# Global attention, then six layers of windowed attention and feed-forward

A Trainium2 kernel in raw Bass, and a series of changes to it. Each change is traced through the code, then its result is given.

After a global attention stage, the kernel runs `DEPTH` = 6 layers over `SEQS` = 4 sequences; each layer and sequence is one body `g`, split into two halves `n = 2 * g + a` of four head pairs. PE projects each pair into `ring[0]`, builds scores in `ring[1]` and `ring[2]`, and passes value tiles, squared norms, turned maxima and probability sums through the single bank `N_BANK`. DVE rotates queries and keys and takes maxima, ACT squares, exponentiates and empties banks, Pool finishes the rotation, splits weights and scales outputs, and SP issues loads and the broadcasts through DRAM. While half `n` is attended, half `n + 1` is projected and the feed-forward steps of earlier bodies are interleaved. Order between engines comes only from counting semaphores, with waits computed from `g`, `n` and the pair index.

## The inputs

The reference program's inputs, by name, type and shape:

~~~text
L0_attn_x: float32 [4, 512, 128]
L0_attn_W_kqv: float32 [128, 384]
L0_attn_m: float32 [16, 1, 1]
L0_ffn_Wqkv: float32 [6, 128, 3072]
L0_ffn_q_scale: float32 [6, 64]
L0_ffn_k_scale: float32 [6, 64]
L0_ffn_Wo: float32 [6, 1024, 128]
L0_ffn_ln_g: float32 [6, 128]
L0_ffn_ln_b: float32 [6, 128]
L0_ffn_W1: float32 [6, 128, 682]
L0_ffn_b1: float32 [6, 682]
L0_ffn_W2: float32 [6, 341, 128]
L0_ffn_b2: float32 [6, 128]
~~~

## The kernel

This version passes the check below. Parts that the changes do not touch are left out, as marked.

~~~python
from contextlib import ExitStack
import numpy as np
import concourse.bass as bass
from concourse import mybir
F32 = mybir.dt.float32
F32R = mybir.dt.float32r
BF16 = mybir.dt.bfloat16
ALU = mybir.AluOpType
ACT = mybir.ActivationFunctionType
AX_X = mybir.AxisListType.X
P = 128
SEQS, TOK, D = 4, 512, 128
CHUNKS = TOK // P
HEADS = 16
GLOBAL_DIM = D // HEADS
GROUP = 4
SLOT = P // GROUP
MAX_ROW = 3 * GLOBAL_DIM + 4
GROUPS = SEQS * GROUP
STEPS = 2 * CHUNKS
WARM_BURST = 10
WARM_STEP = 1
DEPTH = 6
DIM_HEAD = 64
INNER = HEADS * DIM_HEAD
PAIRS = INNER // P
WINDOW = 32
BLOCKS = TOK // WINDOW
QK_SCALE = 8.0
FFN = int(D * 4 * 2 / 3)
FFN_TILES = [(j * P, min(P, FFN - j * P)) for j in range(-(-FFN // P))]
NF = len(FFN_TILES)
BODIES = DEPTH * SEQS
HALVES = 2 * BODIES
LN_EPS = 1e-5
MASKED = -1e30
NORM_SHIFT = 20
NORM_CAP = 1e12
LN_EXP = "natural_log_exp_and_others"
MAX_ROWS = 64
SWAP = [i + 1 - 2 * (i % 2) for i in range(SLOT)]
# ... lines 42 to 58 left out
def shape_constants():
# ... lines 60 to 81 left out
    strips = [np.tile(a.reshape(GROUP, SLOT, P).transpose(1, 0, 2).reshape(SLOT, -1), (GROUP, 1))
# ... lines 83 to 107 left out
LOW_Q, LOW_K, SIGN_Q, SIGN_K, M_HI_Q, M_LO_Q, M_HI_K, M_LO_K, C_EPS, C_TINY, C_SHIFT, C_ZERO = range(12)
def build_program(nc, x, w_kqv, m, w_qkv, q_scale, k_scale, w_o, ln_g, ln_b, w_1, b_1, w_2, b_2,
                  rotary, masks, blocks, wide, out):
    with ExitStack() as ctx:
        def sb(name, shape, dt=F32):
            return ctx.enter_context(nc.sbuf_tensor(name, shape, dt))
        def sem(name):
            return ctx.enter_context(nc.semaphore(name))
        ring = [ctx.enter_context(nc.psum_tensor(f"ring{i}", [P, 2, 512], F32)) for i in range(3)]
        bank = [ring[i // 2][:, i % 2, :] for i in range(6)]
        bank += [ctx.enter_context(nc.psum_tensor(f"bank{i}", [P, 512], F32))[:, :] for i in (6, 7)]
        MASKS = 2 * P + P + TOK + 4 * P
# ... lines 120 to 125 left out
        SQUARES = 2 * P + 2 * SLOT
# ... lines 127 to 131 left out
        def const(i, rows=P):
            return wide_sb[0:rows, SQUARES + 2 * TOK + i:SQUARES + 2 * TOK + i + 1]
# ... lines 134 to 200 left out
        x_rows = nc.dram_tensor("x_rows", (P, SEQS * TOK), F32, kind="Internal").ap()
        r_rows = nc.dram_tensor("r_rows", (2, 8, TOK), F32, kind="Internal").ap()
        inv_rows = nc.dram_tensor("inv_rows", (2, 2 * 8, TOK // 2), F32, kind="Internal").ap()
# ... lines 204 to 248 left out
        a_ot = sem("g_group_turned")
        a_inv = sem("g_sums_inverted")
        a_oe = sem("g_heads_normed")
        a_x1 = sem("g_x_residual")
        a_yt = sem("g_y_turned")
        a_state = sem("g_state_ready")
        s_xr = [sem(f"x_shift{i}_loaded") for i in range(2)]
        s_xc = sem("x_shift_high")
        s_xs = sem("xs_ready")
        s_p = sem("qk_projected")
        s_sq = sem("qk_squared")
        s_sw = sem("halves_swapped")
        s_sin = sem("swapped_times_sin")
        s_cos = sem("qk_times_cos")
        s_rot = sem("qk_rotated")
        s_n2 = sem("norm2")
        s_ln = sem("norm_ln")
        s_r = sem("rnorm")
        s_rd = sem("rnorm_stored")
        s_rb = [sem(f"rnorm{i}_spread") for i in range(2)]
        s_fin = sem("qk_final")
        s_v = sem("v_projected")
        s_ve = sem("v_out")
        s_cp = sem("qk_out")
        s_s = sem("rounded_scores")
        s_mx = sem("max_ready")
        s_tm = sem("max_turned")
        s_nm = sem("max_rows_ready")
        s_st = sem("turned_scores")
        s_e = sem("probs_ready")
        s_sm = sem("sums_ready")
        s_lns = sem("sums_ln")
# ... lines 281 to 306 left out
        O_BANK, TURN_BANK = bank[6], bank[7]
# ... lines 308 to 315 left out
        RING = ring_order()
        PLACE = {step: at for at, step in enumerate(RING)}
# ... lines 318 to 329 left out
        TURNS = turn_order()
        NORMS = [x for x in TURNS if x[0] in "xy"]
        def ring_pair(phase, g, i):
            return ring[PLACE[phase, g, i] % 3]
        F_BANK, N_BANK = bank[6], bank[7]
        HALF = D // 2
        def some(value):
            return not (isinstance(value, int) and value <= 0)
        def queries(j, e):
            return min(2 * WINDOW, TOK - WINDOW * j)
        block = ctx.enter_context(nc.Block())
        @block.sync
        def _(sp):
# ... lines 343 to 352 left out
            def load_pair(l, pair):
                sp.dma_start(w_raw[:, pair % 2, :, :],
                             w_qkv[l, :, :].rearrange("d (t n) -> d t n", t=3)[:, 0:2, pair * P:(pair + 1) * P]
                             ).then_inc(s_raw[pair % 2], 16)
            def load_values(l, a):
                at = 2 * INNER + a * INNER // 2
                sp.dma_start(wv_sb[:, 4 * a:4 * a + 4, :],
                             w_qkv[l, :, at:at + INNER // 2].rearrange("d (p n) -> d p n", p=4)).then_inc(s_wv, 16)
            def load_tables(l, par):
                sp.dma_start(tab_sb[:, par * 4 * TOK:(par + 1) * 4 * TOK], rotary.rearrange("p i t -> p (i t)")
                             ).then_inc(s_traw, 16)
            def load_wo(l):
                sp.dma_start(wo_sb[:], w_o[l, :, :].rearrange("(a p) n -> p a n", p=P)).then_inc(s_wo, 16)
            def load_w1(l, par):
                sp.dma_start(tab_sb[:, par * 4 * TOK:par * 4 * TOK + 2 * FFN], w_1[l, :, :]).then_inc(s_w1, 16)
            def load_w2(l):
                sp.dma_start(w2_sb[:, 0:NF - 1, :], w_2[l, 0:(NF - 1) * P, :].rearrange("(a p) n -> p a n", p=P)
                             ).then_inc(s_w2, 16)
                sp.dma_start(w2_sb[0:FFN_TILES[-1][1], NF - 1, :], w_2[l, (NF - 1) * P:FFN, :]).then_inc(s_w2, 16)
            def shifted_input(g, s):
                if some(g - 1):
                    sp.wait_ge(s_v, PAIRS * (g - 1))
                    sp.wait_ge(s_xs, g - 1)
                sp.wait_ge(f_x, 1 if g < SEQS else g - 2)
                at = s * TOK
                sp.dma_start(x_shift[0:HALF, s % 2, :], state[0:HALF, at:at + TOK]).then_inc(s_xr[g % 2], 16)
                sp.dma_start(x_shift[HALF:P, s % 2, 1:TOK], state[HALF:P, at:at + TOK - 1]).then_inc(s_xr[g % 2], 16)
            def store_norms(c, k):
                sp.wait_ge(s_r, c + 1)
                if some(c - 1):
                    sp.wait_ge(s_rb[k], 32 * (c // 2))
                sp.dma_start(r_rows[k, :, :], r_norm[0:P:SLOT // 2, :]).then_inc(s_rd, 16)
            def spread_norms(c, k):
                if some(c - 1):
                    sp.wait_ge(s_fin, c - 1)
                sp.wait_ge(s_rd, 16 * (c + 1))
                for h in range(2):
                    sp.dma_start(r_all[DIM_HEAD * h:DIM_HEAD * (h + 1), k, :, :],
                                 r_rows[k, h:8:2, :].partition_broadcast(DIM_HEAD)).then_inc(s_rb[k], 16)
            def store_inverses(n, a):
                sp.wait_ge(s_inv, n + 1)
                if some(n - 1):
                    sp.wait_ge(s_ib, 32 * (n - 1))
                sp.dma_start(inv_rows[a, :, :], inv_sums[0:P:8, :]).then_inc(s_id, 16)
            def spread_inverses(n, a):
# ... lines 398 to 400 left out
                for h in range(2):
                    sp.dma_start(inv_all[DIM_HEAD * h:DIM_HEAD * (h + 1), :, :, :].rearrange("p a b t -> p (a b) t"),
                                 inv_rows[a, 8 * h:8 * h + 8, :].partition_broadcast(DIM_HEAD)).then_inc(s_ib, 16)
            def body(l, s, par, first, last):
                g = SEQS * l + s
                l_next = l + 1 if s == SEQS - 1 and not last else None
                for a in range(2):
                    n = 2 * g + a
                    nxt = not (last and s == SEQS - 1 and a == 1)
                    if l_next is not None:
                        sp.wait_ge(s_v, 8 * SEQS * l + 28 + 4 * a)
                        load_values(l_next, a)
                        for i in range(2):
                            sp.wait_ge(s_w, PAIRS * l_next + 4 * a + i - 1)
                            load_pair(l_next, 4 * a + i)
                    if nxt:
                        store_norms(2 * n + 2, 0)
                        spread_norms(2 * n + 2, 0)
                    if a == 1 and g + 2 < BODIES:
                        shifted_input(g + 2, (s + 2) % SEQS)
                    if s == 0 and not first and a == 1:
                        sp.wait_ge(f_wo, SEQS * l)
                        load_wo(l)
                    if s == 1 and not first and a == 0:
                        sp.wait_ge(s_rot, 8 * SEQS * l)
                        load_w1(l, 1 - par)
                    if s == 1 and not first and a == 1:
                        sp.wait_ge(f_w2, SEQS * l)
                        load_w2(l)
                    if s == 1 and not last and a == 1:
                        sp.wait_ge(s_w1s, l + 1)
                        load_tables(l + 1, 1 - par)
                    if l_next is not None:
                        for i in range(2, 4):
                            sp.wait_ge(s_w, PAIRS * l_next + 4 * a + i - 1)
                            load_pair(l_next, 4 * a + i)
                    if nxt:
                        store_norms(2 * n + 3, 1)
                        spread_norms(2 * n + 3, 1)
                    store_inverses(n, a)
                    spread_inverses(n, a)
            def layer(l, par, first=False, last=False):
                for s in range(SEQS):
                    body(l, s, par, first, last)
# ... lines 445 to 451 left out
            with nc.allow_non_contiguous_dma("per-feature parameters, once"):
                for i, src in enumerate((q_scale, k_scale)):
                    cols = src.rearrange("l d -> d l")
                    for h in range(2):
                        base = h * DIM_HEAD
                        for a in range(2):
                            for k in range(2):
                                b = a if k == 0 else 1 - a
                                sp.dma_start(scales[base + b:base + DIM_HEAD - 1 + b:2, 2 * k + i, :],
                                             cols[a * DIM_HEAD // 2:(a + 1) * DIM_HEAD // 2, :]).then_inc(s_par, 16)
                for i, src in enumerate((ln_g, ln_b, b_2)):
                    sp.dma_start(vecs[:, i, :], src.rearrange("l d -> d l")).then_inc(s_par, 16)
# ... lines 464 to 490 left out
        PARAM_LOADS = 16 + 3 + 2 * NF
        CONST_LOADS = 4 + 4
        @block.gpsimd
        def _(pool):
            pool.memset(m_col[:], 0.0).then_inc(s_zero, 1)
            def split_pair(l, pair):
                pool.wait_ge(s_raw[pair % 2], 16 * (PAIRS // 2 * l + pair // 2 + 1))
                hi, lo = w_hi[:, :, pair, :], w_lo[:, :, pair, :]
                raw = w_raw[:, pair % 2, :, :].rearrange("p t (h a j) -> p t h a j", h=2, a=2)
                hi, lo = (part.rearrange("p t (h j a) -> p t h a j", h=2, a=2) for part in (hi, lo))
                for a in range(2):
                    one = pool.tensor_tensor(hi[:, :, :, a, :], raw[:, :, :, a, :],
                                             zero.unsqueeze(2).unsqueeze(3).to_broadcast([P, 2, 2, DIM_HEAD // 2]), ALU.add)
                one.then_inc(p_hi, 1)
                pool.wait_ge(p_hi, PAIRS * l + pair + 1)
                for a in range(2):
                    one = pool.tensor_tensor(lo[:, :, :, a, :], raw[:, :, :, a, :], hi[:, :, :, a, :].bitcast(F32),
                                             ALU.subtract)
                one.then_inc(s_w, 1)
            def add(m, par, i):
                l = m // (PAIRS * SEQS)
                sin = tab_sb[:, (l % 2) * 4 * TOK + 2 * TOK:(l % 2) * 4 * TOK + 4 * TOK].rearrange("p (i t) -> p i t", i=2)
                part, dst = swapped[m % 2][:], rot[:, par, i, :, :]
                if m % (PAIRS * SEQS) == 0:
                    pool.wait_ge(s_tab, l + 1)
                pool.wait_ge(s_sq, m + 1)
                pool.tensor_tensor(part, part, sin, ALU.mult).then_inc(s_sin, 1)
                pool.wait_ge(s_sin, m + 1)
                pool.wait_ge(s_cos, m + 1)
                pool.tensor_tensor(dst, dst, part, ALU.add).then_inc(s_rot, 1)
            def scale_out(n, g, a):
                pool.wait_ge(s_ib, 32 * (n + 1))
                pool.wait_ge(s_oe, 2 * n + 2)
                for u in range(2):
                    dst = o_feat[:, 4 * a + 2 * u:4 * a + 2 * u + 2, :].rearrange("p g (q t) -> p g q t", q=2)
                    pool.tensor_tensor(dst, dst, inv_all[:, :, 2 * u:2 * u + 2, :].rearrange("p q g t -> p g q t"),
                                       ALU.mult).then_inc(s_nrm, 1)
            def shifted_parts(g, s):
                raw, hi, lo = x_shift[:, s % 2, :], xs_parts[:, 2 * (s % 2), :], xs_parts[:, 2 * (s % 2) + 1, :]
                pool.wait_ge(s_xr[g % 2], 32 * (g // 2 + 1))
                if some(g - 1):
                    pool.wait_ge(s_p, PAIRS * (g - 1))
                pool.tensor_tensor(hi, raw, zero.to_broadcast([P, TOK]), ALU.add).then_inc(s_xc, 1)
                pool.wait_ge(s_xc, g + 1)
                pool.tensor_tensor(lo, raw, hi.bitcast(F32), ALU.subtract).then_inc(s_xs, 1)
            def split_w1(l, par):
                pool.wait_ge(s_w1, 16 * (l + 1))
                if some(l):
                    pool.wait_ge(f_h, 2 * NF * SEQS * l)
                raw = tab_sb[:, par * 4 * TOK:par * 4 * TOK + 2 * FFN]
                pool.tensor_tensor(w1_hi[:], raw, zero.to_broadcast([P, 2 * FFN]), ALU.add).then_inc(p_w1, 1)
                pool.wait_ge(p_w1, l + 1)
                pool.tensor_tensor(w1_lo[:], raw, w1_hi[:].bitcast(F32), ALU.subtract).then_inc(s_w1s, 1)
            def scale_tables(l, par):
                pool.wait_ge(s_traw, 16 * (l + 1))
                tables = tab_sb[:, par * 4 * TOK:(par + 1) * 4 * TOK].rearrange("p (i t) -> p i t", i=4)
                for k in range(4):
                    one = pool.tensor_tensor(tables[:, k, :], tables[:, k, :],
                                             scales[:, k, bass.ds(l, 1)].to_broadcast([P, TOK]), ALU.mult)
                one.then_inc(s_tab, 1)
            def body(l, s, par, first, last):
                g = SEQS * l + s
                for a in range(2):
                    n = 2 * g + a
                    nxt = not (last and s == SEQS - 1 and a == 1)
                    if a == 0 and not (last and s == SEQS - 1):
                        shifted_parts(g + 1, (s + 1) % SEQS)
                    for i in range(4):
                        if nxt:
                            add(4 * n + 4 + i, 1 - a, i)
                        if s == SEQS - 1 and not last:
                            pool.wait_ge(s_p, PAIRS * g + 4 * a + i + 1)
                            split_pair(l + 1, 4 * a + i)
                        if i == 0 and not (first and s == 0 and a == 0):
                            scale_out(n - 1, g, 1 - a)
                        if s == 1 and a == 1 and i == 0:
                            split_w1(l, 1 - par)
                        if s == 2 and a == 1 and i == 0 and not last:
                            scale_tables(l + 1, 1 - par)
            pool.wait_ge(s_const, 16 * CONST_LOADS)
            def split_group(g, k):
# ... lines 572 to 575 left out
                pool.tensor_tensor(qa[:, g % GROUP, :] if k == 0 else ka[g % GROUP], part_hi[:], scaled[:], ALU.add
                                   ).then_inc(a_qk, 1)
            for pair in range(PAIRS):
                split_pair(0, pair)
            pool.wait_ge(s_par, 16 * PARAM_LOADS)
# ... lines 581 to 586 left out
            for i in range(4):
                add(i, 0, i)
            def layer(l, par, first=False, last=False):
                for s in range(SEQS):
                    body(l, s, par, first, last)
# ... lines 592 to 597 left out
        def _(pe):
            def three(dst, lhs, rhs, stop=True):
                (lh, ll), (rh, rl) = lhs, rhs
                pe.matmul(dst, lh, rh, start=True, stop=False)
                pe.matmul(dst, lh, rl, start=False, stop=False)
                return pe.matmul(dst, ll, rh, start=False, stop=True)
# ... lines 604 to 627 left out
            def keep_warm(count):
                for _ in range(count):
                    pe.matmul(TURN_BANK[:], eye16, warm16, start=True, stop=True)
# ... lines 631 to 747 left out
            def project(g, a, par, i):
                m = 8 * g + 4 * a + i
                pair = 4 * a + i
                pe.wait_ge(s_w, PAIRS * (g // SEQS) + pair + 1)
                if pair == 0:
                    pe.wait_ge(s_xs, g + 1)
                if some(m):
                    pe.wait_ge(s_cos, m)
                xs = (xs_parts[:, 2 * par, :], xs_parts[:, 2 * par + 1, :])
                for k in range(2):
                    mm = three(bank[k][:], (w_hi[:, k, pair, :], w_lo[:, k, pair, :]), xs)
                mm.then_inc(s_p, 1)
            def norm2(n, c):
                pe.wait_ge(s_sq, 4 * n + 2 * c + 2)
                if n == 0:
                    pe.wait_ge(s_ve, 2 * c + 2)
                elif c == 0:
                    pe.wait_ge(s_nm, n)
                else:
                    pe.wait_ge(s_ve, 4 * n + 3)
                for t in range(4):
                    mm = pe.matmul(N_BANK[SLOT * t:SLOT * (t + 1), :], in_head, sq[:, t // 2, t % 2, :],
                                   start=True, stop=True)
                mm.then_inc(s_n2, 1)
            def value_tile(g, a, par, t):
                n = 2 * g + a
                if t == 0:
                    pe.wait_ge(s_wv, 16 * (2 * (g // SEQS) + a + 1))
                    if isinstance(n, int) and n == 1:
                        pe.wait_ge(s_ln, 2)
                    elif some(n - 1):
                        pe.wait_ge(s_lns, n - 1)
                elif t == 1:
                    pe.wait_ge(s_ve, 4 * n + 1)
                elif t == 2:
                    pe.wait_ge(s_ln, 2 * n + 1)
                elif n == 0:
                    pe.wait_ge(s_ve, 3)
                else:
                    pe.wait_ge(s_ln, 2 * n + 2)
                for j in range(4):
                    for pair in range(GROUP):
                        at = WINDOW * (4 * t + j)
                        mm = pe.matmul(N_BANK[SLOT * pair:SLOT * (pair + 1), j * P:(j + 1) * P],
                                       x_shift[:, par, at:at + WINDOW], wv_sb[:, 4 * a + pair, :], start=True, stop=True)
                mm.then_inc(s_v, 1)
            def max_scores(n, a, u):
                if u == 0:
                    pe.wait_ge(s_fin, 2 * n + 2)
                if some(n):
                    pe.wait_ge(s_oe, 2 * n - 1 + u)
                dst = ring[1 + u]
                for h in range(2):
                    pe.matmul(dst[:, h, :], eye16, query_mask.unsqueeze(1).to_broadcast([P, 2, 2 * P]),
                              start=True, stop=False, skip_group_check=True)
                for pair in range(2):
                    for i in range(CHUNKS):
                        for c in range(4):
                            for h in range(2):
                                rows = slice(DIM_HEAD * h, DIM_HEAD * (h + 1))
                                w = 4 * i + c
                                skip = WINDOW if w == 0 else 0
                                at = pair * 2 * P + i * 2 * WINDOW
                                q0, k0 = 2 * WINDOW * w + 1, 2 * WINDOW * (w - 1) + 1 + 2 * skip
                                mm = pe.matmul(dst[SLOT * c:SLOT * (c + 1), h, at + skip:at + 2 * WINDOW],
                                               rot16[rows, a, 2 * u + pair, 0, q0:q0 + 2 * WINDOW - 1:2],
                                               rot16[rows, a, 2 * u + pair, 1, k0:k0 + 2 * (2 * WINDOW - skip) - 1:2],
                                               start=False, stop=(pair == 1 and i == CHUNKS - 1), skip_group_check=True)
                mm.then_inc(s_s, 1)
            def turn_max(n, last):
                pe.wait_ge(s_mx, 2 * n + 2)
                if not last:
                    pe.wait_ge(s_ve, 4 * n + 6)
                else:
                    pe.wait_ge(s_lns, n)
                for i in range(CHUNKS):
                    mm = pe.matmul(N_BANK[MAX_ROWS:MAX_ROWS + 8, i * P:(i + 1) * P],
                                   neg_max[:, i:i + 29:CHUNKS], eye16, start=True, stop=True)
                mm.then_inc(s_tm, 1)
            def turned_scores(n, a, e):
                if e == 0:
                    pe.wait_ge(s_nm, n + 1)
                dst = ring[1 + e]
                for h in range(2):
                    pe.matmul(dst[:, h, :], pick[e][h], key_rows[0:MAX_ROWS + 8, :], start=True, stop=False,
                              skip_group_check=True)
                for j in range(e, BLOCKS, 2):
                    at, wide_ = WINDOW * j, queries(j, e)
                    for pair in range(GROUP):
                        for h in range(2):
                            rows = slice(DIM_HEAD * h, DIM_HEAD * (h + 1))
                            mm = pe.matmul(dst[SLOT * pair:SLOT * (pair + 1), h, at:at + wide_],
                                           rot[rows, a, pair, 1, at:at + WINDOW], rot[rows, a, pair, 0, at:at + wide_],
                                           start=False, stop=(j + 2 >= BLOCKS), skip_group_check=True)
                mm.then_inc(s_st, 1)
            def sum_probs(n, last):
                pe.wait_ge(s_e, 2 * n + 2)
                if not last:
                    pe.wait_ge(s_ve, 4 * n + 8)
                else:
                    pe.wait_ge(s_nm, n + 1)
                for e in range(2):
                    for t in range(4):
                        q = (t % 2) * TOK // 2
                        mm = pe.matmul(N_BANK[SLOT * t:SLOT * (t + 1), 0:TOK // 2], in_pair,
                                       probs[:, e, t // 2, q:q + TOK // 2], start=(e == 0), stop=(e == 1))
                mm.then_inc(s_sm, 1)
            def attend_local(n, a, e):
                if e == 0:
                    pe.wait_ge(s_ve, 4 * (n + 1))
                for j in range(e, BLOCKS, 2):
                    at, wide_ = WINDOW * j, queries(j, e)
                    for pair in range(GROUP):
                        for h in range(2):
                            keys = slice(SLOT * pair, SLOT * (pair + 1))
                            col = P * j + DIM_HEAD * h
                            mm = pe.matmul(bank[2 + pair][DIM_HEAD * h:DIM_HEAD * (h + 1), at:at + wide_],
                                           v_sb[keys, a, col:col + DIM_HEAD], probs[keys, e, h, at:at + wide_],
                                           start=(e == 0 and j == 0), stop=(e == 1 and j == BLOCKS - 1),
                                           skip_group_check=True)
                if e == 1:
                    mm.then_inc(s_o, 1)
            def ffn_parts(f):
# ... lines 871 to 883 left out
                def mean():
                    pe.wait_ge(f_sh, f + 1)
                    pe.matmul(F_BANK[:], mean_w, x_sh, start=True, stop=True).then_inc(f_mean, 1)
                def var():
                    pe.wait_ge(f_sq, f + 1)
                    pe.matmul(F_BANK[:], mean_w, sq_f, start=True, stop=True).then_inc(f_var, 1)
# ... lines 890 to 910 left out
            def nothing():
                pass
            def body(g, par, new=True, old=True, last=False):
                mine = ffn_parts(g - 1) if new else {}
                late = ffn_parts(g - 2) if old else {}
                for a in range(2):
                    n = 2 * g + a
                    end = last and a == 1
                    gn, an, parn = (g, 1, par) if a == 0 else (g + 1, 0, 1 - par)
                    def step(first, second):
                        (late.get(first, nothing) if a == 0 else mine.get(second, nothing))()
                    if not end:
                        project(gn, an, parn, 0)
                        value_tile(gn, an, parn, 0)
                    step("v0", "mean")
                    max_scores(n, a, 0)
                    if not end:
                        project(gn, an, parn, 1)
                    max_scores(n, a, 1)
                    if not end:
                        value_tile(gn, an, parn, 1)
                    step("", "var")
                    if not end:
                        project(gn, an, parn, 2)
                    turn_max(n, end)
                    step("v1", "")
                    turned_scores(n, a, 0)
                    step("v2", "")
                    if not end:
                        norm2(n + 1, 0)
                        project(gn, an, parn, 3)
                        value_tile(gn, an, parn, 2)
                    turned_scores(n, a, 1)
                    if not end:
                        norm2(n + 1, 1)
                    step("down", "g0")
                    if not end:
                        value_tile(gn, an, parn, 3)
                    if a == 0:
                        mine.get("wo0", nothing)()
                    else:
                        mine.get("g1", nothing)()
                    sum_probs(n, end)
                    attend_local(n, a, 0)
                    if a == 0:
                        mine.get("wo1", nothing)()
                    else:
                        mine.get("g2", nothing)()
                    attend_local(n, a, 1)
            pe.wait_ge(a_state, SEQS)
            project(0, 0, 0, 0)
            value_tile(0, 0, 0, 0)
            project(0, 0, 0, 1)
            value_tile(0, 0, 0, 1)
            norm2(0, 0)
            project(0, 0, 0, 2)
            value_tile(0, 0, 0, 2)
            project(0, 0, 0, 3)
            value_tile(0, 0, 0, 3)
            norm2(0, 1)
            body(0, 0, new=False, old=False)
            body(1, 1, old=False)
# ... lines 973 to 990 left out
        def _(act):
# ... lines 992 to 997 left out
            def turned_x_out(s):
                act.wait_ge(a_xt, s + 1)
                act.activation(xn_t[s % 2][:], TURN_BANK[:], ACT.Copy).then_inc(a_xte, 1)
            def state_out(s):
                act.wait_ge(a_yt, s + 1)
                act.activation(state[:, s * TOK:(s + 1) * TOK], TURN_BANK[:], ACT.Copy).then_inc(a_state, 1)
            def values_out(s):
                act.wait_ge(a_v, s + 1)
# ... lines 1006 to 1062 left out
                    rstd_of("x", s + 1)
                if grp == 1 and s > 0:
                    rstd_of("y", s - 1)
            state_out(SEQS - 1)
            def squares(n, i):
                m = 4 * n + i
                act.wait_ge(s_sw, m + 1)
                if some(2 * n + i // 2):
                    act.wait_ge(s_n2, 2 * n + i // 2)
                act.activation(sq[:, i % 2, :, :], swapped[m % 2][:], ACT.Square).then_inc(s_sq, 1)
            def rnorm(c):
                act.wait_ge(s_n2, c + 1)
                if some(c):
                    act.wait_ge(s_rd, 16 * c)
                else:
                    act.wait_ge(s_xst, 16)
                act.activation(r_norm[:], N_BANK[:], ACT.Ln, bias=const(C_TINY), scale=float(2 ** NORM_SHIFT)
                               ).then_inc(s_ln, 1)
                act.wait_ge(s_ln, c + 1)
                act.activation(r_norm[:], r_norm[:], ACT.Exp, bias=const(C_SHIFT), scale=-0.5).then_inc(s_r, 1)
            def value_out(n, a, t):
                act.wait_ge(s_v, 4 * n + t + 1)
                if t == 0 and some(n - 1):
                    act.wait_ge(s_o, n - 1)
                act.activation(v_sb[:, a, t * TOK:(t + 1) * TOK], N_BANK[:], ACT.Copy).then_inc(s_ve, 1)
            def max_rows(n):
                act.wait_ge(s_tm, n + 1)
                if some(n):
                    act.wait_ge(s_st, 2 * n)
                act.activation(key_rows[MAX_ROWS:MAX_ROWS + 8, :], N_BANK[MAX_ROWS:MAX_ROWS + 8, :], ACT.Copy
                               ).then_inc(s_nm, 1)
            def exps(n, e):
                act.wait_ge(s_st, 2 * n + e + 1)
                if e == 0 and some(n):
                    act.wait_ge(s_o, n)
                act.activation(probs[:, e, :, :], ring[1 + e][:], ACT.Exp).then_inc(s_e, 1)
            def invert_sums(n):
                act.wait_ge(s_sm, n + 1)
                if some(n):
                    act.wait_ge(s_id, 16 * n)
                act.activation(inv_sums[:], N_BANK[:, 0:TOK // 2], ACT.Ln).then_inc(s_lns, 1)
                act.wait_ge(s_lns, n + 1)
                act.activation(inv_sums[:], inv_sums[:], ACT.Exp, scale=-1.0).then_inc(s_inv, 1)
            def ffn_parts(f):
                l = f // SEQS
                def square_f():
                    act.wait_ge(f_cen, f + 1)
                    act.activation(sq_f, x_cen, ACT.Square).then_inc(f_sq, 1)
                def rstd_f_():
                    act.wait_ge(f_var, f + 1)
# ... lines 1113 to 1135 left out
            def nothing():
                pass
            def body(g, new=True, old=True, first=False, last=False):
                mine = ffn_parts(g - 1) if new else {}
                late = ffn_parts(g - 2) if old else {}
                for a in range(2):
                    n = 2 * g + a
                    end = last and a == 1
                    def step(first_, second):
                        (late.get(first_, nothing) if a == 0 else mine.get(second, nothing))()
                    if not (first and a == 0):
                        attended_out(n - 1, g, 1 - a, 0)
                        attended_out(n - 1, g, 1 - a, 1)
                    if not end:
                        squares(n + 1, 0)
                        value_out(n + 1, 1 - a, 0)
                    step("gelu", "square")
                    if not end:
                        squares(n + 1, 1)
                        value_out(n + 1, 1 - a, 1)
                    step("", "rstd")
                    max_rows(n)
                    if not end:
                        squares(n + 1, 2)
                    exps(n, 0)
                    if not end:
                        rnorm(2 * n + 2)
                        squares(n + 1, 3)
                        value_out(n + 1, 1 - a, 2)
                    exps(n, 1)
                    if not end:
                        rnorm(2 * n + 3)
                    step("", "g0")
                    if not end:
                        value_out(n + 1, 1 - a, 3)
                    step("", "g1")
                    invert_sums(n)
                    step("", "g2")
            for i in range(4):
                squares(0, i)
                value_out(0, 0, i)
                if i % 2 == 1:
                    rnorm(i // 2)
            body(0, new=False, old=False, first=True)
            body(1, old=False)
            for g in range(2, BODIES - 1):
# ... lines 1182 to 1186 left out
            late["gelu"]()
            for key in ("square", "rstd", "g0", "g1", "g2", "gelu"):
                mine[key]()
        @block.vector
        def _(dve):
# ... lines 1192 to 1213 left out
            for i, (hi_row, lo_row) in enumerate(((M_HI_Q, M_LO_Q), (M_HI_K, M_LO_K))):
                dve.tensor_scalar(m_cols[:, 4 * i:4 * i + 4], m_lo, const(lo_row), None, ALU.mult).then_inc(v0, 1)
                k += 1
                dve.wait_ge(v0, k)
                dve.scalar_tensor_tensor(out=m_cols[:, 4 * i:4 * i + 4], in0=m_round[:].bitcast(F32),
                                         scalar=const(hi_row), in1=m_cols[:, 4 * i:4 * i + 4],
                                         op0=ALU.mult, op1=ALU.add).then_inc(v0, 1)
                k += 1
                dve.wait_ge(v0, k)
# ... lines 1223 to 1259 left out
            def heads_out(g):
# ... lines 1261 to 1266 left out
                dve.tensor_tensor(o_glob.rearrange("p c (h d) -> p c h d", h=HEADS)[:, :, heads, :],
                                  turned[:, :, :, 0:GLOBAL_DIM],
                                  g_inv[:].unsqueeze(3).to_broadcast([P, CHUNKS, GROUP, GLOBAL_DIM]),
                                  ALU.mult).then_inc(a_oe, 1)
            def add_residual(s):
                dve.wait_ge(a_oe, GROUP * (s + 1))
                xs_ = x_tok[:, s * CHUNKS:(s + 1) * CHUNKS, :]
                dve.tensor_tensor(xs_, xs_, o_glob, ALU.add).then_inc(a_x1, 1)
# ... lines 1275 to 1303 left out
            def rope(g, a, i):
                n = 2 * g + a
                m = 4 * n + i
                l = g // SEQS
                if a == 0 and i == 0:
                    dve.wait_ge(s_tab, l + 1)
                dve.wait_ge(s_p, m + 1)
                if some(m - 1):
                    dve.wait_ge(s_rot, m - 1)
                at = (l % 2) * 4 * TOK
                both = ring[0][:].rearrange("p a t -> p (a t)")
                dve.stream_shuffle(swapped[m % 2][:].rearrange("p a t -> p (a t)"), both, SWAP).then_inc(s_sw, 1)
                if i == 0 and some(n - 1):
                    dve.wait_ge(s_st, 2 * n - 2)
                dve.tensor_tensor(rot[:, a, i, :, :].rearrange("p a t -> p (a t)"), both,
                                  tab_sb[:, at:at + 2 * TOK], ALU.mult).then_inc(s_cos, 1)
            def final(n, a, c):
                dve.wait_ge(s_rb[c], 32 * (n + 1))
                dve.wait_ge(s_rot, 4 * n + 2 * c + 2)
                dst = rot[:, a, 2 * c:2 * c + 2, :, :].rearrange("p g i t -> p (g i) t")
                dve.scalar_tensor_tensor(out=dst, in0=r_all[:, c, :, :], scalar=NORM_CAP, in1=dst, op0=ALU.min, op1=ALU.mult
                                         ).then_inc(s_fin, 1)
            def maxima(n, u):
                if u == 0 and some(n):
                    dve.wait_ge(s_tm, n)
                dve.wait_ge(s_s, 2 * n + u + 1)
                dve.tensor_reduce(neg_max[:, 16 * u:16 * (u + 1)],
                                  ring[1 + u][:].rearrange("p h (g k) -> p (h g) k", k=2 * WINDOW),
                                  AX_X, ALU.max, negate=True).then_inc(s_mx, 1)
            def ffn_parts(f):
                l = f // SEQS
                at = (f % SEQS) * TOK
                def mid():
                    dve.wait_ge(f_wo, f + 1)
                    dve.tensor_tensor(x_mid[:], F_BANK[:], state[:, bass.ds(at, TOK)], ALU.add).then_inc(f_mid, 1)
                    dve.memset(x_sh[HALF:P, 0:1], 0.0)
                    dve.wait_ge(f_mid, f + 1)
                    dve.tensor_copy(x_sh[0:HALF, :], x_mid[0:HALF, :])
                    dve.tensor_copy(x_sh[HALF:P, 1:TOK], x_mid[HALF:P, 0:TOK - 1]).then_inc(f_sh, 1)
                def centre():
                    dve.wait_ge(f_mean, f + 1)
                    dve.tensor_tensor(x_cen, x_sh, F_BANK[:], ALU.subtract).then_inc(f_cen, 1)
                def norm():
                    dve.wait_ge(f_rstd, f + 1)
                    shift = vecs[:, 1, bass.ds(l, 1)]
                    dve.scalar_tensor_tensor(out=y_f, in0=x_cen, scalar=vecs[:, 0, bass.ds(l, 1)],
                                             in1=rstd_f, op0=ALU.mult, op1=ALU.mult).then_inc(f_y, 1)
                    dve.wait_ge(f_y, f + 1)
                    dve.tensor_scalar(y_hi, y_f, shift, None, ALU.add).then_inc(f_yhi, 1)
# ... lines 1353 to 1355 left out
                def product(j):
                    def run():
# ... lines 1358 to 1361 left out
                        dve.scalar_tensor_tensor(out=gates[0:n, j, :], in0=F_BANK[0:n, :],
                                                 scalar=b1_sb[0:n, NF + j, bass.ds(l, 1)], in1=gates[0:n, j, :],
                                                 op0=ALU.add, op1=ALU.mult).then_inc(f_he, 1)
                    return run
                def residual():
# ... lines 1367 to 1372 left out
            def nothing():
                pass
            def body(g, new=True, old=True, last=False):
                mine = ffn_parts(g - 1) if new else {}
                late = ffn_parts(g - 2) if old else {}
                for a in range(2):
                    n = 2 * g + a
                    end = last and a == 1
                    gn, an = (g, 1) if a == 0 else (g + 1, 0)
                    def step(first, second):
                        (late.get(first, nothing) if a == 0 else mine.get(second, nothing))()
                    final(n, a, 1)
                    if not end:
                        rope(gn, an, 0)
                    step("", "centre")
                    maxima(n, 0)
                    if not end:
                        rope(gn, an, 1)
                    maxima(n, 1)
                    step("p0", "")
                    if not end:
                        rope(gn, an, 2)
                    step("p1", "norm")
                    step("p2", "")
                    if not end:
                        rope(gn, an, 3)
                    step("residual", "")
                    if not end:
                        final(n + 1, 1 - a, 0)
                    if a == 0:
                        mine.get("mid", nothing)()
            dve.wait_ge(s_par, 16 * PARAM_LOADS)
            dve.wait_ge(a_state, SEQS)
            dve.wait_ge(s_xst, 16)
            dve.memset(x_shift[HALF:P, :, 0:1], 0.0).then_inc(f_x, 1)
            for i in range(4):
                rope(0, 0, i)
            final(0, 0, 0)
            body(0, new=False, old=False)
            body(1, old=False)
            for g in range(2, BODIES - 1):
                body(g)
            body(BODIES - 1, last=True)
            late, mine = ffn_parts(BODIES - 2), ffn_parts(BODIES - 1)
# ... lines 1417 to 1426 left out
_INS = ['L0_attn_x', 'L0_attn_W_kqv', 'L0_attn_m', 'L0_ffn_Wqkv', 'L0_ffn_q_scale', 'L0_ffn_k_scale', 'L0_ffn_Wo',
        'L0_ffn_ln_g', 'L0_ffn_ln_b', 'L0_ffn_W1', 'L0_ffn_b1', 'L0_ffn_W2', 'L0_ffn_b2']
def kernel(**inputs):
# ... lines 1430 to 1436 left out
    for name, a in host:
        arrays[f"in_{name}"] = a
        args.append(nc.dram_tensor(f"in_{name}", a.shape, mybir.dt.from_np(a.dtype), kind="ExternalInput").ap())
    out = nc.dram_tensor("out_0", (SEQS, TOK, D), F32, kind="ExternalOutput").ap()
# ... lines 1441 to 1444 left out
~~~

## The check

Each version is built for the chip and then run in the instruction-level simulator with its race detector on. The run must end, and the outputs must be finite and agree with the reference within bounds. A version can fail by a data race (a PSUM bank conflict among them), a semaphore race, a deadlock, NaN or inf, wrong values, a read of memory that it has not written, or a refusal by the build. The simulator fills memory that was never written with NaN and refuses most reads of bytes that still belong to an earlier tile.

## Change 1, to the kernel above

~~~diff
--- before.py
+++ after.py
@@ -561,7 +561,7 @@
                         if s == SEQS - 1 and not last:
                             pool.wait_ge(s_p, PAIRS * g + 4 * a + i + 1)
                             split_pair(l + 1, 4 * a + i)
-                        if i == 0 and not (first and s == 0 and a == 0):
+                        if i == 1 and not (first and s == 0 and a == 0):
                             scale_out(n - 1, g, 1 - a)
                         if s == 1 and a == 1 and i == 0:
                             split_w1(l, 1 - par)
@@ -855,6 +855,7 @@
             def attend_local(n, a, e):
                 if e == 0:
                     pe.wait_ge(s_ve, 4 * (n + 1))
+                    pe.wait_ge(s_e, 2 * n + 2)
                 for j in range(e, BLOCKS, 2):
                     at, wide_ = WINDOW * j, queries(j, e)
                     for pair in range(GROUP):
~~~

Pool now runs `scale_out(n - 1, g, 1 - a)` after the second `add` of a half instead of the first, and `attend_local` gains a wait on `s_e`. Two things are to be checked: whether everything that waits on `s_nrm` can still be reached without a cycle through the second `add`, and whether `s_e` reaches `2 * n + 2` without depending on `attend_local(n, a, 0)`.

In half `n` the second `add` has index `4n + 5` and waits for `s_sq` and `s_cos` at `4n + 6`, from `squares(n + 1, 1)` and `rope(gn, an, 1)`. The first `add` already preceded `scale_out`. Newly ahead are PE's first `value_tile`, `max_scores(n, a, 0)` and second `project`, DVE's `maxima(n, 0)`, ACT's first `value_out`, feed-forward steps, Pool's `split_w1` and `scale_tables` in the halves that hold them, whose loads SP issues before half `n`, and, in a layer's last sequence, the second `split_pair`, which waits on `s_p` at `4n + 2` and on a load that SP issues at the start of half `n`. `max_scores` waits on `s_fin` at `2n + 2` and `s_oe` at `2n - 1`, `value_tile` on `s_lns` at `n`. The feed-forward steps belong to body `g - 2` when `a` is 0 and `g - 1` when `a` is 1, hence to halves no later than `n - 2`. `scale_out(n - 1)` writes a later half, and `wo0` stands on PE behind all four `project` calls. The circle stays open.

`exps(n, 0)` and `exps(n, 1)` bring `s_e` to `2n + 2`. They wait on `s_st` from the two `turned_scores`, ahead on PE, and on `s_o` at `n`, from the previous half. `sum_probs(n, end)`, directly before `attend_local(n, a, 0)`, already has `pe.wait_ge(s_e, 2 * n + 2)`, so the new wait is met on arrival.

Verdict: it passes the check.

Result: the version passed the check.

## Change 2, on top of change 1

~~~diff
--- before.py
+++ after.py
@@ -258,7 +258,8 @@
         s_p = sem("qk_projected")
         s_sq = sem("qk_squared")
         s_sw = sem("halves_swapped")
-        s_sin = sem("swapped_times_sin")
+        s_sin = sem("first_swapped_times_sin")
+        s_sin2 = sem("last_swapped_times_sin")
         s_cos = sem("qk_times_cos")
         s_rot = sem("qk_rotated")
         s_n2 = sem("norm2")
@@ -508,14 +509,19 @@
                                              ALU.subtract)
                 one.then_inc(s_w, 1)
             def add(m, par, i):
-                l = m // (PAIRS * SEQS)
-                sin = tab_sb[:, (l % 2) * 4 * TOK + 2 * TOK:(l % 2) * 4 * TOK + 4 * TOK].rearrange("p (i t) -> p i t", i=2)
                 part, dst = swapped[m % 2][:], rot[:, par, i, :, :]
-                if m % (PAIRS * SEQS) == 0:
-                    pool.wait_ge(s_tab, l + 1)
-                pool.wait_ge(s_sq, m + 1)
-                pool.tensor_tensor(part, part, sin, ALU.mult).then_inc(s_sin, 1)
-                pool.wait_ge(s_sin, m + 1)
+                done = 2 * (m // GROUP) + i % 2 + 1
+                if i < 2:
+                    l = m // (PAIRS * SEQS)
+                    at = (l % 2) * 4 * TOK + 2 * TOK
+                    if m % (PAIRS * SEQS) == 0:
+                        pool.wait_ge(s_tab, l + 1)
+                    pool.wait_ge(s_sq, m + 1)
+                    pool.tensor_tensor(part, part, tab_sb[:, at:at + 2 * TOK].rearrange("p (i t) -> p i t", i=2), ALU.mult
+                                       ).then_inc(s_sin, 1)
+                    pool.wait_ge(s_sin, done)
+                else:
+                    pool.wait_ge(s_sin2, done)
                 pool.wait_ge(s_cos, m + 1)
                 pool.tensor_tensor(dst, dst, part, ALU.add).then_inc(s_rot, 1)
             def scale_out(n, g, a):
@@ -930,29 +936,29 @@
                     max_scores(n, a, 1)
                     if not end:
                         value_tile(gn, an, parn, 1)
-                    step("", "var")
                     if not end:
                         project(gn, an, parn, 2)
                     turn_max(n, end)
-                    step("v1", "")
+                    step("v1", "var")
                     turned_scores(n, a, 0)
                     step("v2", "")
                     if not end:
                         norm2(n + 1, 0)
                         project(gn, an, parn, 3)
+                    turned_scores(n, a, 1)
+                    if not end:
                         value_tile(gn, an, parn, 2)
-                    turned_scores(n, a, 1)
+                    step("down", "g0")
                     if not end:
                         norm2(n + 1, 1)
-                    step("down", "g0")
-                    if not end:
-                        value_tile(gn, an, parn, 3)
                     if a == 0:
                         mine.get("wo0", nothing)()
                     else:
                         mine.get("g1", nothing)()
+                    if not end:
+                        value_tile(gn, an, parn, 3)
+                    attend_local(n, a, 0)
                     sum_probs(n, end)
-                    attend_local(n, a, 0)
                     if a == 0:
                         mine.get("wo1", nothing)()
                     else:
@@ -1154,22 +1160,22 @@
                     if not end:
                         squares(n + 1, 1)
                         value_out(n + 1, 1 - a, 1)
+                    max_rows(n)
                     step("", "rstd")
-                    max_rows(n)
-                    if not end:
+                    exps(n, 0)
+                    if not end:
+                        rnorm(2 * n + 2)
                         squares(n + 1, 2)
-                    exps(n, 0)
-                    if not end:
-                        rnorm(2 * n + 2)
                         squares(n + 1, 3)
+                    exps(n, 1)
+                    if not end:
                         value_out(n + 1, 1 - a, 2)
-                    exps(n, 1)
+                    step("", "g0")
                     if not end:
                         rnorm(2 * n + 3)
-                    step("", "g0")
+                    step("", "g1")
                     if not end:
                         value_out(n + 1, 1 - a, 3)
-                    step("", "g1")
                     invert_sums(n)
                     step("", "g2")
             for i in range(4):
@@ -1318,6 +1324,12 @@
                     dve.wait_ge(s_st, 2 * n - 2)
                 dve.tensor_tensor(rot[:, a, i, :, :].rearrange("p a t -> p (a t)"), both,
                                   tab_sb[:, at:at + 2 * TOK], ALU.mult).then_inc(s_cos, 1)
+            def sines(g, a, i):
+                m = 8 * g + 4 * a + i
+                at = ((g // SEQS) % 2) * 4 * TOK
+                part = swapped[m % 2][:].rearrange("p a t -> p (a t)")
+                dve.wait_ge(s_sq, m + 1)
+                dve.tensor_tensor(part, part, tab_sb[:, at + 2 * TOK:at + 4 * TOK], ALU.mult).then_inc(s_sin2, 1)
             def final(n, a, c):
                 dve.wait_ge(s_rb[c], 32 * (n + 1))
                 dve.wait_ge(s_rot, 4 * n + 2 * c + 2)
@@ -1397,6 +1409,8 @@
                     step("p2", "")
                     if not end:
                         rope(gn, an, 3)
+                        sines(gn, an, 2)
+                        sines(gn, an, 3)
                     step("residual", "")
                     if not end:
                         final(n + 1, 1 - a, 0)
@@ -1408,6 +1422,8 @@
             dve.memset(x_shift[HALF:P, :, 0:1], 0.0).then_inc(f_x, 1)
             for i in range(4):
                 rope(0, 0, i)
+            sines(0, 0, 2)
+            sines(0, 0, 3)
             final(0, 0, 0)
             body(0, new=False, old=False)
             body(1, old=False)
~~~

The change moves the sine product of each half's last two pairs from `add` to `sines` on the vector engine, and reorders PE and ACT steps in `body`. Two things are to be checked: whether each `swapped` buffer passes through `rope`, `squares`, `sines` and `add` in that order without a cycle, and whether the unchanged waits still order every `N_BANK` write and read.

`rope` for index m waits on `s_rot` at m - 1, so `add(m - 2)` has read `swapped[m % 2]` before the shuffle rewrites it. `squares` waits on `s_sw` at m + 1, and `sines` on `s_sq` at m + 1. `done` allots two counts per half to each of `s_sin` and `s_sin2`: 1 and 2, then 3 and 4. On DVE, `sines` follows the fourth `rope`, which needs no `add` past the half's second. `squares(n + 1, 2)` needs `norm2(n + 1, 0)`, whose inputs, two squares and `max_rows(n)`, stand earlier on ACT; `squares(n + 1, 3)` needs the fourth `rope`. Neither needs `sines`.

PE writes `N_BANK` in the old order: value tiles 0 and 1, `turn_max`, `norm2` 0, tile 2, `norm2` 1, tile 3, `sum_probs`. ACT reads in that order, each read behind `s_v`, `s_tm`, `s_n2` or `s_sm`. The writes wait for the preceding read: `s_lns` n (`s_ln` 2 for n = 0), `s_ve` 4n+5 and 4n+6, `s_nm` n+1, `s_ln` 2n+3, `s_ve` 4n+7, `s_ln` 2n+4, `s_ve` 4n+8. The last half uses `s_lns` n and `s_nm` n+1. `attend_local`, now before `sum_probs`, carries its own `s_e` wait. The moved feed-forward steps stay matched: `var` follows `turn_max` as `rstd` follows `max_rows`, and on both engines `g0` precedes the second norm and `g1` precedes tile 3.

Verdict: it passes the check.

Result: the version passed the check.

## Change 3, to the kernel above

~~~diff
--- before.py
+++ after.py
@@ -252,7 +252,7 @@
         a_x1 = sem("g_x_residual")
         a_yt = sem("g_y_turned")
         a_state = sem("g_state_ready")
-        s_xr = [sem(f"x_shift{i}_loaded") for i in range(2)]
+        s_xr = sem("x_shift_loaded")
         s_xc = sem("x_shift_high")
         s_xs = sem("xs_ready")
         s_p = sem("qk_projected")
@@ -265,7 +265,7 @@
         s_ln = sem("norm_ln")
         s_r = sem("rnorm")
         s_rd = sem("rnorm_stored")
-        s_rb = [sem(f"rnorm{i}_spread") for i in range(2)]
+        s_rb = sem("rnorm_spread")
         s_fin = sem("qk_final")
         s_v = sem("v_projected")
         s_ve = sem("v_out")
@@ -375,12 +375,12 @@
                     sp.wait_ge(s_xs, g - 1)
                 sp.wait_ge(f_x, 1 if g < SEQS else g - 2)
                 at = s * TOK
-                sp.dma_start(x_shift[0:HALF, s % 2, :], state[0:HALF, at:at + TOK]).then_inc(s_xr[g % 2], 16)
-                sp.dma_start(x_shift[HALF:P, s % 2, 1:TOK], state[HALF:P, at:at + TOK - 1]).then_inc(s_xr[g % 2], 16)
+                sp.dma_start(x_shift[0:HALF, s % 2, :], state[0:HALF, at:at + TOK]).then_inc(s_xr, 16)
+                sp.dma_start(x_shift[HALF:P, s % 2, 1:TOK], state[HALF:P, at:at + TOK - 1]).then_inc(s_xr, 16)
             def store_norms(c, k):
                 sp.wait_ge(s_r, c + 1)
                 if some(c - 1):
-                    sp.wait_ge(s_rb[k], 32 * (c // 2))
+                    sp.wait_ge(s_rb, 32 * (c - 1))
                 sp.dma_start(r_rows[k, :, :], r_norm[0:P:SLOT // 2, :]).then_inc(s_rd, 16)
             def spread_norms(c, k):
                 if some(c - 1):
@@ -388,7 +388,7 @@
                 sp.wait_ge(s_rd, 16 * (c + 1))
                 for h in range(2):
                     sp.dma_start(r_all[DIM_HEAD * h:DIM_HEAD * (h + 1), k, :, :],
-                                 r_rows[k, h:8:2, :].partition_broadcast(DIM_HEAD)).then_inc(s_rb[k], 16)
+                                 r_rows[k, h:8:2, :].partition_broadcast(DIM_HEAD)).then_inc(s_rb, 16)
             def store_inverses(n, a):
                 sp.wait_ge(s_inv, n + 1)
                 if some(n - 1):
@@ -513,7 +513,7 @@
                 part, dst = swapped[m % 2][:], rot[:, par, i, :, :]
                 if m % (PAIRS * SEQS) == 0:
                     pool.wait_ge(s_tab, l + 1)
-                pool.wait_ge(s_sq, m + 1)
+                pool.wait_ge(s_sw, m + 1)
                 pool.tensor_tensor(part, part, sin, ALU.mult).then_inc(s_sin, 1)
                 pool.wait_ge(s_sin, m + 1)
                 pool.wait_ge(s_cos, m + 1)
@@ -527,7 +527,7 @@
                                        ALU.mult).then_inc(s_nrm, 1)
             def shifted_parts(g, s):
                 raw, hi, lo = x_shift[:, s % 2, :], xs_parts[:, 2 * (s % 2), :], xs_parts[:, 2 * (s % 2) + 1, :]
-                pool.wait_ge(s_xr[g % 2], 32 * (g // 2 + 1))
+                pool.wait_ge(s_xr, 32 * (g + 1))
                 if some(g - 1):
                     pool.wait_ge(s_p, PAIRS * (g - 1))
                 pool.tensor_tensor(hi, raw, zero.to_broadcast([P, TOK]), ALU.add).then_inc(s_xc, 1)
@@ -753,6 +753,7 @@
                     pe.wait_ge(s_xs, g + 1)
                 if some(m):
                     pe.wait_ge(s_cos, m)
+                    pe.wait_ge(s_sq, m)
                 xs = (xs_parts[:, 2 * par, :], xs_parts[:, 2 * par + 1, :])
                 for k in range(2):
                     mm = three(bank[k][:], (w_hi[:, k, pair, :], w_lo[:, k, pair, :]), xs)
@@ -1066,10 +1067,10 @@
             state_out(SEQS - 1)
             def squares(n, i):
                 m = 4 * n + i
-                act.wait_ge(s_sw, m + 1)
+                act.wait_ge(s_p, m + 1)
                 if some(2 * n + i // 2):
                     act.wait_ge(s_n2, 2 * n + i // 2)
-                act.activation(sq[:, i % 2, :, :], swapped[m % 2][:], ACT.Square).then_inc(s_sq, 1)
+                act.activation(sq[:, i % 2, :, :], ring[0][:], ACT.Square).then_inc(s_sq, 1)
             def rnorm(c):
                 act.wait_ge(s_n2, c + 1)
                 if some(c):
@@ -1318,7 +1319,7 @@
                 dve.tensor_tensor(rot[:, a, i, :, :].rearrange("p a t -> p (a t)"), both,
                                   tab_sb[:, at:at + 2 * TOK], ALU.mult).then_inc(s_cos, 1)
             def final(n, a, c):
-                dve.wait_ge(s_rb[c], 32 * (n + 1))
+                dve.wait_ge(s_rb, 32 * (2 * n + c + 1))
                 dve.wait_ge(s_rot, 4 * n + 2 * c + 2)
                 dst = rot[:, a, 2 * c:2 * c + 2, :, :].rearrange("p g i t -> p (g i) t")
                 dve.scalar_tensor_tensor(out=dst, in0=r_all[:, c, :, :], scalar=NORM_CAP, in1=dst, op0=ALU.min, op1=ALU.mult
~~~

The change merges each of the `s_xr` and `s_rb` pairs into one semaphore and makes `squares` read `ring[0]` instead of `swapped`. Two things are to be checked: whether each wait on a merged semaphore can be met only by the loads it needs and earlier ones, and whether `squares` is ordered against the other accesses to `ring[0]`, by `project` and `rope`.

Each `shifted_input(g, s)` issues two DMAs, adding 32 to `s_xr`, and `shifted_parts` waits for `32 * (g + 1)`. SP's `body` calls `shifted_input(g + 2, ...)`, so bodies 0 and 1 are loaded ahead of it. For both, `some(g - 1)` is false and the only wait is `f_x` at 1, so four DMAs can be in flight on one semaphore. Pool's wait for body 0 is 32. The Trainium skill's DMA page says a DMA's engines each post +1 as their data lands, and that a shared semaphore can be filled by the later transfer. Counts that some engines post early for body 1's loads can bring the sum to 32 while other engines are still writing body 0's rows of `x_shift`. Pool may then split stale rows.

`s_rb` has the same fault: the spread for 2n + 3 does not wait for that for 2n + 2. At `ring[0]`, `project` waits on `s_cos` and `s_sq`, but `squares` and `rope` both read behind `s_p` with no wait between them, two engines unordered on the same banks. Both come later, since the first `project` waits on `s_xs` at 1, behind Pool's wait.

Verdict: it fails with a semaphore race.

Result: the version failed with a semaphore race.

~~~text
SemaphoreRace: Pool (I-1595) waits for semaphore $147 x_shift_loaded >= 32, which can be met by SP (I-111) (incremented it to 16), SP (I-112) (incremented it to 32) and also by SP (I-114) (incremented it to 48), SP (I-115) (incremented it to 64): on hardware the wait may pass after either.
~~~
